# A change to a kernel

A Trainium2 kernel in raw Bass. Each change is traced through the code before it is run; then its result is given, and at the end why.

## The inputs

From the reference program:

~~~python
kernel_name = 'mk_xattn_ffn_d1_seqx_r2_bac3b0'
~~~

The reference program's inputs, by name, type and shape:

~~~text
x: float32 [8, 512, 512]
ctx_1024: float32 [8, 512, 512]
L0_xattn_W_proj: float32 [512, 512]
L0_xattn_b_proj: float32 [512]
L0_ffn_wf: float32 [512, 512]
L0_ffn_uf: float32 [512, 512]
L0_ffn_bf: float32 [512]
L0_ffn_wi: float32 [512, 512]
L0_ffn_ui: float32 [512, 512]
L0_ffn_bi: float32 [512]
L0_ffn_wc: float32 [512, 512]
L0_ffn_uc: float32 [512, 512]
L0_ffn_bc: float32 [512]
L0_ffn_wo: float32 [512, 512]
L0_ffn_uo: float32 [512, 512]
L0_ffn_bo: float32 [512]
L0_ffn_in_c: float32 [512]
~~~

## The kernel

This version passes the check below. Parts that the changes do not touch are left out, as marked.

~~~python
from contextlib import ExitStack
import concourse.bass as bass
from concourse import mybir
F32 = mybir.dt.float32
F32R = mybir.dt.float32r
ALU = mybir.AluOpType
ACT = mybir.ActivationFunctionType
P = 128
HEAD = 32
HPG = P // HEAD
WINDOW = 64
KEYS = P + 2 * WINDOW
EPS = 1e-5
NEG = -3.0e38
DMA = 16
def bass_xattn_ffn(nc, x, x_t, ctx_rows, ctx_t, w_proj, b_proj, w_gates, u_gates, biases, w_out, u_out, b_out, in_c,
                   out, x1_dram, x2_dram, x2t_dram, recip_dram):
    B, T, D = x.shape
    TT = T // P
    G = D // P
    SCALE = float(HEAD) ** -0.5
    NG = 3
    UNITS = NG * G
    TILES = B * TT
    SLOTS = TILES * G
    ALL_UNITS = B * UNITS
    KSTEPS = 2 * G
    KEY0 = [max(P * t - WINDOW, 0) for t in range(TT)]
    SEEN = [min(P * (t + 1) + WINDOW, T) - KEY0[t] for t in range(TT)]
    MASK0 = [WINDOW + KEY0[t] - (P * t - WINDOW) for t in range(TT)]
    MASKW = KEYS + 2 * WINDOW
    HALF_SEES = [[slice(max(P * t + WINDOW * (a - 1), 0) - KEY0[t], min(P * t + WINDOW * (a + 2), T) - KEY0[t])
                  for a in range(2)] for t in range(TT)]
    OWN0 = [P * t - KEY0[t] for t in range(TT)]
    BLK = 32
    SIDES = []
# ... lines 37 to 42 left out
    SIDE_Q = [slice(WINDOW if t == 0 else 0, WINDOW if t == TT - 1 else P) for t in range(TT)]
    FIRST_CELL = G * TT + 3
    OWN_BANKS = FIRST_CELL + 1
    WHOLE = OWN_BANKS // G
    SENT = 2 * TT + 1
    FIRST_TWO = G * SENT
    TURNED_X = SENT + 2
    XR = 4
    PAIR = 2
    MOVED = [j for j in range(SENT - 1, TILES) if j % TT < TT - 1]
    def moved(n):
        return sum(j < n for j in MOVED)
    def moves_landed(n):
        return DMA * (P // BLK) * moved(n)
    def by_tensor(n):
        return n - moved(n)
    def split_by(n):
        return max([j + 1 for j in range(n) if j not in MOVED], default=0)
    chunks = [(gt, u, k) for gt in range(NG) for u in (1, 0) for k in range(0, G, PAIR)]
    NCH = len(chunks)
# ... lines 63 to 66 left out
    state_read = max(j for j, (_, part) in enumerate(cell_order) if part >= G)
    orders = [[(u, k) for u in range(UNITS) for k in range(G)]] + [cell_order] * (B - 1)
    first_of = [{u: min(j for j, (v, _) in enumerate(o) if v == u) for u in range(UNITS)} for o in orders]
    last_of = [{u: max(j for j, (v, _) in enumerate(o) if v == u) for u in range(UNITS)} for o in orders]
    products = [(b, j) for b in range(B) for j in range(len(orders[b]))]
    PER_SLOT = [len(o) // (TT * G) for o in orders]
    def v_loads(i):
        if G * i >= OWN_BANKS:
            return 1 + (i % TT > 0) + (i % TT < TT - 1)
        return 2
    steps = []
    cells_done = 0
    gates_due = []
    renewals = []
    late = []
    def cells(n):
        nonlocal cells_done
        for b, j in products[cells_done:cells_done + n]:
            u, _ = orders[b][j]
            steps.append(("cell", (b, j)))
            if j == last_of[b][u]:
                steps.append(("gate", UNITS * b + u))
                gates_due.append((cells_done + products[cells_done:].index((b, j)), ("blend", UNITS * b + u)))
            if b > 0 and j == state_read:
                renewals.extend(("state", G * b + m) for m in range(G - 1))
        cells_done += min(n, len(products) - cells_done)
    def gates(ago=0):
        steps.extend(late)
        late.clear()
        while gates_due and cells_done - gates_due[0][0] > ago:
            _, (kind, unit) = gates_due.pop(0)
            steps.append((kind, unit))
            b, u = unit // UNITS, unit % UNITS
            if u == UNITS - 1 or (b == 0 and u % NG == NG - 1):
                late.append(("state", G * b + u // NG))
    def renew():
        steps.extend(renewals)
        renewals.clear()
    def tile_steps(kind, i):
        if 0 <= i < TILES:
            steps.append((kind, i))
    steps += [("load_x", 0), ("load_k", 0), ("load_x", 1), ("load_v", 0), ("load_x", 2)]
    steps += [("load_k", 1), ("load_v", 1)]
    steps += [("ln1", 0), ("ln1b", 0), ("bias", 0), ("query", 0), ("query_out", 0)]
    steps += [("score", 0), ("ln1", 1), ("score", 1), ("exp", 0), ("recip", 0)]
    SPLIT_AT = {1: [0], 2: [1], G: [2, 3], 2 * G: [4, 5, 6], 3 * G: [7, 8, 9], 4 * G: [10, 11]}
    LOAD_AT = {0: [0, 1, 2], 1: [3], G - 1: [4], G: [5], G + 2: [6], G + 3: [7], 2 * G + 2: [8], 2 * G + 3: [9],
               3 * G: [10], 3 * G + 1: [11]}
    STATE_CHUNKS = [max(c for c in range(NCH) if chunks[c][:2] == (gt, 1)) for gt in range(NG)]
    row_at = {G + 1: 0, 3 * G + 1: 1, 4 * G + 1: 2}
    n = 0
    while cells_done < len(products):
# ... lines 119 to 124 left out
                tile_steps("ln1", i + 2)
# ... lines 126 to 207 left out
            tile_steps("ln1", i + 2)
# ... lines 209 to 233 left out
        if n - 1 in row_at:
            steps.append(("column_sum", row_at[n - 1]))
        if s == 2:
            steps.extend(("rest", c) for c in SPLIT_AT.get(n - 2, [])[2:3])
        if n + 1 < SLOTS:
            steps.append(("recip", n + 1))
            if n + 1 >= OWN_BANKS:
                steps.append(("sides", n + 1))
        if s == 0:
            tile_steps("ln1b", i + 1)
            steps.extend(("rest", c) for c in SPLIT_AT.get(n, [])[0:1])
            tile_steps("bias", i + 1)
            if not early:
# ... lines 247 to 257 left out
                tile_steps("ln1", i + 2)
# ... lines 259 to 283 left out
    RING = 8
# ... lines 285 to 291 left out
    HALF = D // 2
    H_RING = 6
    with ExitStack() as ctx:
        def sb(name, shape, dt):
            return ctx.enter_context(nc.sbuf_tensor(name, shape, dt))
        def pb(name):
            return ctx.enter_context(nc.psum_tensor(name, [P, 512], F32))
        def sem(name):
            return ctx.enter_context(nc.semaphore(name))
        gate_w = sb("gate_w", [P, NG, 2, 2, G, D], F32R)
        state = sb("state", [P, G, T], F32)
        with nc.sbuf_tensor("early_w", [P, 2 * G, D], F32) as early_w:
            raw_w = [early_w[:, k:k + PAIR, :] for k in range(0, 2 * G, PAIR)]
        RAW = len(raw_w)
        x2t_odd = sb("x2t_odd", [P, 2, G, T], F32R)
        x2t_even = sb("x2t_even", [P, 2, G, T], F32R)
        x2t = [x2t_even, x2t_odd]
        state_hi = sb("state_hi", [P, G, T], F32R)
        state_lo = sb("state_lo", [P, G, T], F32R)
        proj_w = sb("proj_w", [P, 2, G, D], F32R)
        wp = state
        xr = sb("xr", [P, XR, D], F32)
        tile_row = sb("tile_row", [P, D], F32)
        xn = x2 = tile_row
        attn = tile_row[:, :].rearrange("p (g q) -> p g q", g=G)
        queries = sb("queries", [P, G, P], F32)
        keys = sb("keys", [P, 2, G, KEYS], F32)
        values = sb("values", [P, 2, 2, D], F32)
        probs = sb("probs", [P, 2, HPG, KEYS], F32)
        probs_t = sb("probs_t", [P, 2 * HPG, P], F32)
        recip = sb("recip", [P, G, P], F32)
# ... lines 323 to 328 left out
        mask = sb("mask", [P, MASKW], F32)
        ident = sb("ident", [P, P], F32)
# ... lines 331 to 335 left out
        MEAN, RSTD = HPG * G, HPG * G + 6
# ... lines 337 to 349 left out
        ps_a = [pb(f"ps_a{h}") for h in range(HPG)]
        ps_v = pb("ps_v")
        ps_m = pb("ps_m")
        ps_g = [pb("ps_g0"), pb("ps_g1")]
        x_in = [sem(f"x_in{r}") for r in range(XR)]
        k_in = [sem("k_in0"), sem("k_in1")]
        v_in = [sem("v_in0"), sem("v_in1")]
# ... lines 357 to 360 left out
        recip_sent = sem("recip_sent"); recip_in = sem("recip_in")
        xt_in = sem("xt_in"); norm_in = sem("norm_in"); x2_sent = sem("x2_sent"); x2_moved = sem("x2_moved")
        raw_in = sem("raw_in"); bo_in = sem("bo_in")
        x2t_in = {b: sem(f"x2t_in{b}") for b in range(B - 2)}
        x1_in = [sem(f"x1_in{r}") for r in range(X1_RING)]
        stored = [sem(f"stored{r}") for r in range(H_RING)]
        consts = sem("consts"); rstd1 = sem("rstd1"); rstd2 = sem("rstd2"); xr_ready = sem("xr_ready")
        inv = sem("inv"); w_lo = sem("w_lo"); summed = sem("summed")
        attn_split = sem("attn_split"); wp_lo = sem("wp_lo")
        stat1 = sem("stat1"); aggr1 = sem("aggr1"); var1 = sem("var1"); ln1 = sem("ln1")
        centred = sem("centred")
        masked = sem("masked"); inverted = sem("inverted"); inv_turned = sem("inv_turned"); padded = sem("padded"); banks_zero = sem("banks_zero"); turned_b = sem("turned_b"); cleared = sem("cleared")
        attn_t = sem("attn_t"); x1_done = sem("x1_done")
# ... lines 374 to 391 left out
        base = state
# ... lines 393 to 396 left out
        h_ring += [xr[:, r, :] for r in range(XR)]
        x2t_home = {B - 1: x2t[(B - 1) % 2], B - 2: x2t[B % 2]}
        for r, b in enumerate(range(B - 3, 1, -1)):
            x2t_home[b] = gate_w[:, 1 + r // 2, r % 2]
        x2t_home[1] = x2t_home[B - 1]
        x2t_home[0] = x2t_home[B - 2]
        ps_turn = [ps_g[0] if n < OWN_BANKS else ps_a[n % 2 if n >= FIRST_TWO else 0] for n in range(SLOTS)]
        sides_t = keys[:, 1].rearrange("p g k -> p (g k)").rearrange("p (h q) -> p h q", q=P)
        own_home = [probs_t[:, 0:HPG] if n < FIRST_TWO or n % 2 == 0 else probs_t[:, HPG:2 * HPG] for n in range(SLOTS)]
        side_home = [sides_t[:, HPG * (n % 2):HPG * (n % 2) + HPG] if n >= FIRST_TWO else probs_t[:, HPG:2 * HPG]
                     for n in range(SLOTS)]
        score_at = [KEYS * (n % 2) if n >= FIRST_TWO + 2 else 0 for n in range(SLOTS)]
        key_home = [i % 2 if i < SENT else 0 for i in range(TILES)]
        ps_ring = ps_a + [ps_v, ps_m] + ps_g
        block = ctx.enter_context(nc.Block())
        def need(eng, s, n):
            if n > 0:
                eng.wait_ge(s, n)
        @block.sync
        def _(sp):
# ... lines 417 to 420 left out
            x_cols = x_t.rearrange("b (g p) k -> b p g k", p=P)
            def load_x1(first, last):
                for o in range(first, last):
                    b, t = outs[o]
                    sp.dma_start(x1_ring[o % X1_RING], x1_rows[TT * b + t]).then_inc(x1_in[o % X1_RING], DMA)
            for kind, i in steps:
# ... lines 427 to 431 left out
                if kind == "load_k":
                    need(sp, scored, G * (i if i >= SENT else i - 1))
                    sp.dma_start(keys[:, key_home[i], :, 0:SEEN[t]], k_cols[b, :, :, KEY0[t]:KEY0[t] + SEEN[t]])\
                      .then_inc(k_in[key_home[i]], DMA)
                if kind == "load_v":
                    need(sp, valued, G * (i - 1))
                    own = P * t if G * i >= OWN_BANKS else KEY0[t]
                    sp.dma_start(values[:, i % 2, 0], ctx_rows[b, own:own + P, :]).then_inc(v_in[i % 2], DMA)
                    if G * i < OWN_BANKS:
                        sp.dma_start(values[0:SEEN[t] - P, i % 2, 1], ctx_rows[b, own + P:own + SEEN[t], :])\
                          .then_inc(v_in[i % 2], DMA)
                    if G * i >= OWN_BANKS and t > 0:
                        sp.dma_start(values[0:WINDOW, i % 2, 1], ctx_rows[b, own - WINDOW:own, :])\
                          .then_inc(v_in[i % 2], DMA)
                    if G * i >= OWN_BANKS and t < TT - 1:
                        sp.dma_start(values[WINDOW:P, i % 2, 1], ctx_rows[b, own + P:own + P + WINDOW, :])\
                          .then_inc(v_in[i % 2], DMA)
                if kind == "load_wp":
                    sp.dma_start(wp[:, :, :], w_proj.rearrange("(k p) n -> p k n", p=P)).then_inc(wp_in, DMA)
                if kind == "load_w":
                    gt, u, k = chunks[i]
                    rows = (u_gates if u else w_gates)[gt][k * P:(k + PAIR) * P, :]
                    need(sp, w_lo, PAIR * (i - RAW + 1))
                    sp.dma_start(raw_w[i % RAW], rows.rearrange("(k p) n -> p k n", p=P)).then_inc(w_in[i], DMA)
                if kind == ("stat2" if i in MOVED else "ln2b"):
                    sp.wait_ge(x1_done, i + 1)
# ... lines 458 to 506 left out
            def reload(b):
                for part in range(2):
                    sp.dma_start(x2t_home[b][:, part].bitcast(F32), x2t_dram[b, :, part]).then_inc(x2t_in[b], DMA)
# ... lines 510 to 537 left out
            for r in range(H_RING):
                sp.wait_ge(stored[r], DMA * (len(range(r, len(outs), H_RING)) + (r == last % H_RING)))
        @block.gpsimd
        def _(pool):
            pool.memset(ident[:, :], 0.0).then_inc(consts, 1)
            pool.memset(mask[:, :], 0.0).then_inc(consts, 1)
            pool.memset(half[:, :], -0.5).then_inc(consts, 1)
            pool.wait_ge(consts, 3)
            pool.affine_select(out=ident[:, :], in_=ident[:, :], compare_op=ALU.not_equal, fill=1.0,
                               base=0, pattern=[[-1, P]], channel_multiplier=1).then_inc(consts, 1)
            pool.affine_select(out=mask[:, :], in_=mask[:, :], compare_op=ALU.is_ge, fill=NEG,
                               base=-WINDOW, pattern=[[1, MASKW]], channel_multiplier=-1).then_inc(consts, 1)
            pool.wait_ge(consts, 5)
            pool.affine_select(out=mask[:, :], in_=mask[:, :], compare_op=ALU.is_ge, fill=NEG,
                               base=3 * WINDOW, pattern=[[-1, MASKW]], channel_multiplier=1).then_inc(consts, 1)
            for kind, i in steps:
                if kind == "ln1":
                    pool.wait_ge(var1, i + 1)
                    pool.tensor_tensor(rs1[:, i % 2:i % 2 + 1], ve1[:, i % 2:i % 2 + 1], half[:, :], ALU.pow)\
                        .then_inc(rstd1, 1)
                if kind == "bias":
                    if i < TURNED_X:
                        pool.wait_ge(ln1, i + 1)
                    else:
                        pool.wait_ge(stat1, i + 1)
                    if i == 0:
                        pool.wait_ge(bp_in, DMA)
                    pool.tensor_tensor(xr[:, i % XR, :], xr[:, i % XR, :], bp_row[:, :], ALU.add).then_inc(xr_ready, 1)
                if kind == "rest":
                    gt, u, k0 = chunks[i]
                    for k in range(k0, k0 + PAIR):
                        pool.wait_ge(w_hi, PAIR * i + k - k0 + 1)
                        pool.tensor_tensor(gate_w[:, gt, u, 1, k, :], raw_w[i % RAW][:, k - k0, :],
                                           gate_w[:, gt, u, 0, k, :].bitcast(F32), ALU.subtract).then_inc(w_lo, 1)
                if kind == "split_proj":
                    for k in range(i, i + PAIR):
                        pool.wait_ge(wp_hi, k + 1)
                        pool.tensor_tensor(proj_w[:, 1, k, :], wp[:, k, :], proj_w[:, 0, k, :].bitcast(F32),
                                           ALU.subtract).then_inc(wp_lo, 1)
# ... lines 577 to 587 left out
                if kind == "stat2":
                    pool.wait_ge(var2, i + 1)
                    pool.tensor_tensor(rs2[:, i % 2:i % 2 + 1], ve2[:, i % 2:i % 2 + 1], half[:, :], ALU.pow)\
                        .then_inc(rstd2, 1)
            for o in range(len(outs) - 1):
                pool.wait_ge(tanhed, o + 1)
                pool.wait_ge(x1_in[o % X1_RING], DMA * (o // X1_RING + 1))
                row = h_ring[o % H_RING]
                pool.tensor_tensor(row, row, x1_ring[o % X1_RING], ALU.add).then_inc(summed, 1)
        @block.tensor
        def _(pe):
            def product(ps, lhs, rhs, start, stop):
                pe.matmul(ps, lhs[0], rhs[0], start=start, stop=False)
                pe.matmul(ps, lhs[0], rhs[1], start=False, stop=False)
                return pe.matmul(ps, lhs[1], rhs[0], start=False, stop=stop)
            def keep_busy(times):
                for _ in range(times):
                    pe.transpose(ps_v[:, 0:P], ident[:, :], ident[:, :])
            pe.wait_ge(consts, 4)
            keep_busy(16)
            for kind, i in steps:
                if (kind, i) == ("score", 0):
# ... lines 610 to 612 left out
                if kind == "query":
                    pe.wait_ge(ln1, i + 1)
                    need(pe, q_ready, i)
                    if i > SENT:
# ... lines 617 to 619 left out
                    for g in range(G):
                        mm = pe.transpose(ps_m[:, g * P:(g + 1) * P], xn[:, g * P:(g + 1) * P], ident[:, :])
                    mm.then_inc(q_turned, 1)
                if kind == "score":
                    tile, g = i // G, i % G
                    if g == 0:
                        pe.wait_ge(k_in[key_home[tile]], DMA * key_home[:tile + 1].count(key_home[tile]))
                        pe.wait_ge(q_ready, tile + 1)
                    if i >= FIRST_TWO + 2:
                        pe.wait_ge(masked, HPG * (i - i % 2))
                        pe.wait_ge(turned_a, i - i % 2)
                    else:
                        need(pe, masked, HPG * i)
                        if i - 2 >= OWN_BANKS:
                            pe.wait_ge(turned_a, i - 1)
                    if i == 0:
                        pe.wait_ge(banks_zero, HPG)
                    for a in range(2):
                        q, k = slice(WINDOW * a, WINDOW * (a + 1)), HALF_SEES[tile % TT][a]
                        for h in range(HPG):
                            rows = slice(HEAD * h, HEAD * (h + 1))
                            mm = pe.matmul(ps_a[h][q, score_at[i] + k.start:score_at[i] + k.stop], queries[rows, g, q],
                                           keys[rows, key_home[tile], g, k], start=True, stop=True)
                    mm.then_inc(scored, 1)
                if kind == "turn":
                    own = OWN0[i // G % TT]
                    if i < OWN_BANKS:
                        need(pe, turned_a, i)
                        need(pe, turned_b, i)
                        for c in range(2):
                            some = min(SEEN[i // G % TT] - c * P, P)
                            for h in range(HPG):
                                pe.wait_ge(expd, HPG * i + h + 1)
                                mm = pe.transpose(ps_g[c][0:some, h * P:(h + 1) * P],
                                                  probs[:, i % 2, h, c * P:c * P + some], ident[:, :])
                            mm.then_inc((turned, turned_2)[c], 1)
                        continue
                    if i >= FIRST_TWO:
                        pe.wait_ge(masked, HPG * (i - i % 2 + 2))
                    else:
                        pe.wait_ge(masked, HPG * (i + 1) + 1)
                    for h in range(HPG):
                        pe.wait_ge(expd, HPG * i + h + 1)
                        mm = pe.transpose(ps_turn[i][:, h * P:(h + 1) * P], probs[:, i % 2, h, own:own + P], ident[:, :])
                    mm.then_inc(turned, 1)
                if kind == "value":
                    tile, g = i // G, i % G
                    pe.wait_ge(turned_a, i + 1)
                    pe.wait_ge(turned_b, i + 1)
                    if g == 0:
                        pe.wait_ge(v_in[tile % 2], DMA * sum(v_loads(j) for j in range(tile % 2, tile + 1, 2)))
                        need(pe, attn_t, tile)
                    if i < OWN_BANKS:
                        for c in range(2):
                            some = min(SEEN[tile % TT] - c * P, P)
                            for h in range(HPG):
                                d = slice(g * P + HEAD * h, g * P + HEAD * (h + 1))
                                mm = pe.matmul(ps_v[HEAD * h:HEAD * (h + 1), g * P:(g + 1) * P],
                                               values[0:some, tile % 2, c, d], probs_t[0:some, HPG * c + h, :],
                                               start=(c == 0), stop=(c == 1))
                        mm.then_inc(valued, 1)
                        continue
                    for h in range(HPG):
                        d = slice(g * P + HEAD * h, g * P + HEAD * (h + 1))
                        pe.matmul(ps_v[HEAD * h:HEAD * (h + 1), g * P:(g + 1) * P], values[:, tile % 2, 0, d],
                                  own_home[i][:, h, :], start=True, stop=False)
                    side = SIDE_Q[tile % TT]
                    for h in range(HPG):
                        d = slice(g * P + HEAD * h, g * P + HEAD * (h + 1))
                        mm = pe.matmul(ps_v[HEAD * h:HEAD * (h + 1), g * P + side.start:g * P + side.stop],
                                       values[:, tile % 2, 1, d], side_home[i][:, h, side],
                                       start=False, stop=True)
                    mm.then_inc(valued, 1)
                if kind == "row":
                    pe.wait_ge(c0_lo, 1)
                    pe.wait_ge(w_lo, PAIR * (STATE_CHUNKS[i] + 1))
                    pe.wait_ge(q_ready, min(n for n in row_at if row_at[n] == i) // G + 2)
                    for k in range(G):
                        for part in range(2):
                            mm = pe.matmul(ps_m[0:HEAD, :], c0_cols[:, k, :], gate_w[:, i, 1, part, k, :],
                                           start=(k == 0 and part == 0), stop=(k == G - 1 and part == 1))
                    mm.then_inc(row_done, 1)
                if kind == "spread":
                    pe.wait_ge(inv, G * (i + 1))
# ... lines 704 to 788 left out
        def _(act):
# ... lines 790 to 793 left out
            for kind, i in steps:
# ... lines 795 to 801 left out
                    act.wait_ge(c0_zero, 1)
                    act.activation(c0_cols[:, :, 0], c0[:, :], ACT.Copy).then_inc(c0_hi, 1)
                if kind == "exp":
                    need(act, inverted, i - 2 * G + 1)
                    for h in range(HPG):
                        act.wait_ge(masked, HPG * i + h + 1)
                        row = probs[:, i % 2, h, 0:SEEN[i // G % TT]]
                        act.activation(row, row, ACT.Exp, bias=rowmin[:, i % 2, h:h + 1], scale=-1.0,
                                       accum_out=rowsum[:, i // G % 2, i % G, h:h + 1]).then_inc(expd, 1)
                if kind == "turn":
                    act.wait_ge(turned, i + 1)
                    need(act, valued, i - i % 2 if i >= FIRST_TWO else i)
                    act.activation(own_home[i], ps_turn[i][:, :].rearrange("p (a q) -> p a q", a=HPG), ACT.Copy)\
# ... lines 815 to 818 left out
                if kind == "halves":
                    act.wait_ge(attn_t, i + 1)
                    need(act, projected, i)
                    act.activation(attn_hi[:, :, :], attn if i < SENT else recip[:, :, :], ACT.Copy).then_inc(attn_round, 1)
                if kind == "split_proj":
                    if i == 0:
# ... lines 825 to 878 left out
        def _(dve):
# ... lines 880 to 883 left out
            for kind, i in steps:
# ... lines 885 to 893 left out
                if kind == "ln1b":
# ... lines 895 to 903 left out
                    dve.tensor_scalar(xn[:, :], xr[:, i % XR, :], mv1[:, r, 0:1], rs1[:, r:r + 1],
                                      ALU.subtract, ALU.mult).then_inc(ln1, 1)
                if kind == "query_norm":
                    mean, rstd = [norm_rows[:, a, :].unsqueeze(1).to_broadcast([P, G, P]) for a in range(2)]
                    dve.wait_ge(xt_in, DMA * (i - TURNED_X + 1))
                    dve.wait_ge(norm_in, 2 * DMA * (i - TURNED_X + 1))
                    dve.tensor_tensor(queries[:, :, :], queries[:, :, :], mean, ALU.subtract).then_inc(centred, 1)
                    dve.wait_ge(centred, i - TURNED_X + 1)
                    dve.tensor_tensor(queries[:, :, :], queries[:, :, :], rstd, ALU.mult).then_inc(q_ready, 1)
                if kind == "score":
                    t = i // G % TT
                    dve.wait_ge(scored, i + 2 - i % 2 if i >= FIRST_TWO + 2 else i + 1)
                    need(dve, expd, HPG * (i - 1))
                    if i - 2 >= OWN_BANKS:
                        dve.wait_ge(turned_b, i - 1)
                    for h in range(HPG):
                        dve.tensor_tensor_reduce(probs[:, i % 2, h, 0:SEEN[t]],
                                                 ps_a[h][:, score_at[i]:score_at[i] + SEEN[t]],
                                                 mask[:, MASK0[t]:MASK0[t] + SEEN[t]], -SCALE, -NEG, ALU.add, ALU.min,
                                                 rowmin[:, i % 2, h:h + 1]).then_inc(masked, 1)
                if kind == "recip":
                    r, g = i // G % 2, i % G
                    dve.wait_ge(expd, HPG * (i + 1))
                    if i == 0:
                        dve.wait_ge(padded, 1)
                    need(dve, inv, min(i - G + 1, G * SENT))
                    need(dve, inv_turned, i // G - SENT)
                    dve.reciprocal(inv_rows[:, :, g], rowsum[:, r, g, :]).then_inc(inverted, 1)
                if kind == "send":
                    dve.wait_ge(inverted, G * (i + 1))
                    need(dve, recip_sent, DMA * (i - SENT))
                    dve.wait_ge(rstd1, min(i + 3, TILES))
                    dve.transpose(invsum_t[:, :], invsum[:, :]).then_inc(inv_turned, 1)
                if kind == "turn" and i < OWN_BANKS:
                    some = min(SEEN[i // G % TT] - P, P)
                    dve.wait_ge(turned_2, i + 1)
                    need(dve, valued, i)
                    dve.tensor_copy(probs_t[0:some, HPG:2 * HPG, :],
                                    ps_g[1][0:some, :].rearrange("p (a q) -> p a q", a=HPG)).then_inc(turned_b, 1)
                if kind == "sides":
                    dve.wait_ge(expd, HPG * (i + 1))
                    dve.wait_ge(valued, i - i % 2 if i >= FIRST_TWO else i)
                    if i == OWN_BANKS:
                        dve.memset(side_home[i], 0.0).then_inc(cleared, 1)
                        dve.wait_ge(cleared, 1)
                    if i == FIRST_TWO:
                        dve.memset(sides_t, 0.0).then_inc(cleared, 1)
                        dve.wait_ge(cleared, 2)
                    for queries_of, keys_of, col in SIDES[i // G % TT]:
                        q = slice(BLK * queries_of, BLK * (queries_of + 1))
                        turn = dve.transpose(side_home[i][BLK * keys_of:BLK * (keys_of + 1), :, q],
                                             probs[q, i % 2, :, col:col + BLK])
                    turn.then_inc(turned_b, 1)
                if kind == "mult":
                    dve.wait_ge(valued, G * (i + 1))
                    if i < SENT:
                        dve.wait_ge(recip_out, i + 1)
                        dve.tensor_tensor(tile_row[:, :], ps_v[:, :], tile_row[:, :], ALU.mult).then_inc(attn_t, 1)
                    else:
                        dve.wait_ge(recip_in, DMA * (i - SENT + 1))
                        dve.tensor_tensor(recip_row, ps_v[:, :], recip_row, ALU.mult).then_inc(attn_t, 1)
                if kind == "resid":
                    row = xr[:, i % XR, :]
                    dve.wait_ge(projected, i + 1)
                    dve.wait_ge(xr_ready, i + 1)
                    dve.tensor_tensor(row, ps_m[:, :], row, ALU.add).then_inc(x1_done, 1)
                if kind == "stat2":
                    r = i % 2
# ... lines 972 to 1093 left out
def kernel(x, ctx_1024, L0_xattn_W_proj, L0_xattn_b_proj, L0_ffn_wf, L0_ffn_uf, L0_ffn_bf, L0_ffn_wi,
# ... lines 1095 to 1098 left out
    def transposed(a):
        return np.ascontiguousarray(np.swapaxes(np.asarray(a), -1, -2))
    def columns(a):
        return np.ascontiguousarray(np.asarray(a).reshape(-1, P).T)
# ... lines 1103 to 1113 left out
    d = {n: nc.dram_tensor(n, a.shape, mybir.dt.from_np(a.dtype), kind="ExternalInput").ap()
         for n, a in arrays.items()}
    out = nc.dram_tensor("out", arrays["x"].shape, F32, kind="ExternalOutput").ap()
    x1_dram = nc.dram_tensor("x1_dram", arrays["x"].shape, F32, kind="Internal").ap()
    B, T, D = arrays["x"].shape
    x2_dram = nc.dram_tensor("x2_dram", (B * T // P, P, D), F32, kind="Internal").ap()
    recip_dram = nc.dram_tensor("recip_dram", (B * T // P, HEAD, P), F32, kind="Internal").ap()
    x2t_dram = nc.dram_tensor("x2t_dram", (B, P, 2, D // P, T), F32, kind="Internal").ap()
# ... lines 1122 to 1128 left out
~~~

## The check

Each version is built for the chip and then run in the instruction-level simulator with its race detector on. The run must end, and the outputs must be finite and agree with the reference within bounds. A version can fail by a data race, a semaphore race, a deadlock, NaN or inf, wrong values, a read of memory that it has not written, or a refusal by the build. The simulator fills memory that was never written with NaN and refuses most reads of bytes that still belong to an earlier tile.

## Change 1, to the kernel above

~~~diff
--- before.py
+++ after.py
@@ -70,10 +70,17 @@
     last_of = [{u: max(j for j, (v, _) in enumerate(o) if v == u) for u in range(UNITS)} for o in orders]
     products = [(b, j) for b in range(B) for j in range(len(orders[b]))]
     PER_SLOT = [len(o) // (TT * G) for o in orders]
+    SIDE_HALVES = [[a for a in range(2) if (t > 0, t < TT - 1)[a]] for t in range(TT)]
+    SIDE_COL = [[0, OWN0[t] + P] for t in range(TT)]
+    ROW = P + WINDOW
+    def wrapped(i):
+        return i < SENT and len(SIDE_HALVES[i % TT]) == 2
+    def row_cols(n, h):
+        if wrapped(n // G):
+            return slice(WINDOW, KEYS) if h % 2 == 0 else slice(0, ROW)
+        return slice(0, SEEN[n // G % TT])
     def v_loads(i):
-        if G * i >= OWN_BANKS:
-            return 1 + (i % TT > 0) + (i % TT < TT - 1)
-        return 2
+        return 1 + len(SIDE_HALVES[i % TT])
     steps = []
     cells_done = 0
     gates_due = []
@@ -108,7 +115,7 @@
     steps += [("load_x", 0), ("load_k", 0), ("load_x", 1), ("load_v", 0), ("load_x", 2)]
     steps += [("load_k", 1), ("load_v", 1)]
     steps += [("ln1", 0), ("ln1b", 0), ("bias", 0), ("query", 0), ("query_out", 0)]
-    steps += [("score", 0), ("ln1", 1), ("score", 1), ("exp", 0), ("recip", 0)]
+    steps += [("score", 0), ("ln1", 1), ("score", 1), ("exp", 0), ("recip", 0), ("wrap_mask", 0)]
     SPLIT_AT = {1: [0], 2: [1], G: [2, 3], 2 * G: [4, 5, 6], 3 * G: [7, 8, 9], 4 * G: [10, 11]}
     LOAD_AT = {0: [0, 1, 2], 1: [3], G - 1: [4], G: [5], G + 2: [6], G + 3: [7], 2 * G + 2: [8], 2 * G + 3: [9],
                3 * G: [10], 3 * G + 1: [11]}
@@ -237,7 +244,7 @@
             steps.extend(("rest", c) for c in SPLIT_AT.get(n - 2, [])[2:3])
         if n + 1 < SLOTS:
             steps.append(("recip", n + 1))
-            if n + 1 >= OWN_BANKS:
+            if n + 1 >= FIRST_TWO:
                 steps.append(("sides", n + 1))
         if s == 0:
             tile_steps("ln1b", i + 1)
@@ -306,6 +313,9 @@
         x2t_odd = sb("x2t_odd", [P, 2, G, T], F32R)
         x2t_even = sb("x2t_even", [P, 2, G, T], F32R)
         x2t = [x2t_even, x2t_odd]
+        with nc.sbuf_tensor("early_rows", [P, 2 * G, D], F32) as early_rows:
+            wrap_mask = early_rows[:, G - 2, 0:KEYS]
+            right_v = [early_rows[:, G - 1, :], early_rows[:, 2 * G - 1, :]]
         state_hi = sb("state_hi", [P, G, T], F32R)
         state_lo = sb("state_lo", [P, G, T], F32R)
         proj_w = sb("proj_w", [P, 2, G, D], F32R)
@@ -364,6 +374,7 @@
         x2t_in = {b: sem(f"x2t_in{b}") for b in range(B - 2)}
         x1_in = [sem(f"x1_in{r}") for r in range(X1_RING)]
         stored = [sem(f"stored{r}") for r in range(H_RING)]
+        wrap_consts = sem("wrap_consts")
         consts = sem("consts"); rstd1 = sem("rstd1"); rstd2 = sem("rstd2"); xr_ready = sem("xr_ready")
         inv = sem("inv"); w_lo = sem("w_lo"); summed = sem("summed")
         attn_split = sem("attn_split"); wp_lo = sem("wp_lo")
@@ -400,11 +411,22 @@
             x2t_home[b] = gate_w[:, 1 + r // 2, r % 2]
         x2t_home[1] = x2t_home[B - 1]
         x2t_home[0] = x2t_home[B - 2]
+        ps_sides = [ps_g[1] if n < OWN_BANKS else ps_a[1] for n in range(FIRST_TWO)]
+        turned_sides = probs_t[:, HPG:2 * HPG, :].rearrange("p a q -> p (a q)")
+        prob_rows = [probs[:, r].rearrange("p h k -> p (h k)") for r in range(2)]
+        def side_values(i, a):
+            return right_v[i % 2] if wrapped(i) and a == 1 else values[:, i % 2, 1]
+        def side_of(i, h, a):
+            if wrapped(i // G):
+                rows = slice(WINDOW * (h % PAIR), WINDOW * (h % PAIR + 1))
+                at = P * (h // PAIR) + WINDOW * a
+            else:
+                rows, at = slice(0, WINDOW), WINDOW * h
+            return rows, slice(at, at + WINDOW)
         ps_turn = [ps_g[0] if n < OWN_BANKS else ps_a[n % 2 if n >= FIRST_TWO else 0] for n in range(SLOTS)]
         sides_t = keys[:, 1].rearrange("p g k -> p (g k)").rearrange("p (h q) -> p h q", q=P)
         own_home = [probs_t[:, 0:HPG] if n < FIRST_TWO or n % 2 == 0 else probs_t[:, HPG:2 * HPG] for n in range(SLOTS)]
-        side_home = [sides_t[:, HPG * (n % 2):HPG * (n % 2) + HPG] if n >= FIRST_TWO else probs_t[:, HPG:2 * HPG]
-                     for n in range(SLOTS)]
+        side_home = [sides_t[:, HPG * (n % 2):HPG * (n % 2) + HPG] for n in range(SLOTS)]
         score_at = [KEYS * (n % 2) if n >= FIRST_TWO + 2 else 0 for n in range(SLOTS)]
         key_home = [i % 2 if i < SENT else 0 for i in range(TILES)]
         ps_ring = ps_a + [ps_v, ps_m] + ps_g
@@ -435,15 +457,21 @@
                       .then_inc(k_in[key_home[i]], DMA)
                 if kind == "load_v":
                     need(sp, valued, G * (i - 1))
-                    own = P * t if G * i >= OWN_BANKS else KEY0[t]
+                    own = P * t
                     sp.dma_start(values[:, i % 2, 0], ctx_rows[b, own:own + P, :]).then_inc(v_in[i % 2], DMA)
-                    if G * i < OWN_BANKS:
-                        sp.dma_start(values[0:SEEN[t] - P, i % 2, 1], ctx_rows[b, own + P:own + SEEN[t], :])\
-                          .then_inc(v_in[i % 2], DMA)
-                    if G * i >= OWN_BANKS and t > 0:
+                    if i < SENT:
+                        for a in SIDE_HALVES[t]:
+                            first = KEY0[t] + SIDE_COL[t][a]
+                            rows = ctx_rows[b, first:first + WINDOW, :]
+                            if wrapped(i):
+                                sp.dma_start(side_values(i, a), rows.unsqueeze(0).to_broadcast([PAIR, WINDOW, D]))\
+                                  .then_inc(v_in[i % 2], DMA)
+                            else:
+                                sp.dma_start(values[0:WINDOW, i % 2, 1], rows).then_inc(v_in[i % 2], DMA)
+                    if i >= SENT and t > 0:
                         sp.dma_start(values[0:WINDOW, i % 2, 1], ctx_rows[b, own - WINDOW:own, :])\
                           .then_inc(v_in[i % 2], DMA)
-                    if G * i >= OWN_BANKS and t < TT - 1:
+                    if i >= SENT and t < TT - 1:
                         sp.dma_start(values[WINDOW:P, i % 2, 1], ctx_rows[b, own + P:own + P + WINDOW, :])\
                           .then_inc(v_in[i % 2], DMA)
                 if kind == "load_wp":
@@ -551,6 +579,22 @@
             pool.affine_select(out=mask[:, :], in_=mask[:, :], compare_op=ALU.is_ge, fill=NEG,
                                base=3 * WINDOW, pattern=[[-1, MASKW]], channel_multiplier=1).then_inc(consts, 1)
             for kind, i in steps:
+                if kind == "wrap_mask":
+                    sides = wrap_mask.rearrange("p (b c) -> p b c", c=WINDOW)[:, 0:4:3, :]
+                    own = wrap_mask[:, WINDOW:WINDOW + P]
+                    pool.memset(wrap_mask, 0.0).then_inc(wrap_consts, 1)
+                    pool.wait_ge(wrap_consts, 1)
+                    pool.affine_select(out=sides[0:WINDOW], in_=sides[0:WINDOW], compare_op=ALU.is_ge, fill=NEG,
+                                       base=0, pattern=[[0, 2], [1, WINDOW]], channel_multiplier=-1).then_inc(wrap_consts, 1)
+                    pool.wait_ge(wrap_consts, 2)
+                    pool.affine_select(out=sides[WINDOW:P], in_=sides[WINDOW:P], compare_op=ALU.is_ge, fill=NEG,
+                                       base=0, pattern=[[0, 2], [-1, WINDOW]], channel_multiplier=1).then_inc(wrap_consts, 1)
+                    pool.wait_ge(wrap_consts, 3)
+                    pool.affine_select(out=own, in_=own, compare_op=ALU.is_ge, fill=NEG,
+                                       base=WINDOW, pattern=[[1, P]], channel_multiplier=-1).then_inc(wrap_consts, 1)
+                    pool.wait_ge(wrap_consts, 4)
+                    pool.affine_select(out=own, in_=own, compare_op=ALU.is_ge, fill=NEG,
+                                       base=WINDOW, pattern=[[-1, P]], channel_multiplier=1).then_inc(wrap_consts, 1)
                 if kind == "ln1":
                     pool.wait_ge(var1, i + 1)
                     pool.tensor_tensor(rs1[:, i % 2:i % 2 + 1], ve1[:, i % 2:i % 2 + 1], half[:, :], ALU.pow)\
@@ -600,6 +644,38 @@
                 pe.matmul(ps, lhs[0], rhs[0], start=start, stop=False)
                 pe.matmul(ps, lhs[0], rhs[1], start=False, stop=False)
                 return pe.matmul(ps, lhs[1], rhs[0], start=False, stop=stop)
+            def turn_sides(i):
+                t = i // G % TT
+                if wrapped(i // G):
+                    for h in range(0, HPG, PAIR):
+                        at = KEYS * h + ROW
+                        mm = pe.transpose(ps_sides[i][:, WINDOW * h:WINDOW * h + P], prob_rows[i % 2][:, at:at + P], ident[:, :])
+                else:
+                    a = SIDE_HALVES[t][0]
+                    q, k = slice(WINDOW * a, WINDOW * (a + 1)), slice(SIDE_COL[t][a], SIDE_COL[t][a] + WINDOW)
+                    for h in range(HPG):
+                        mm = pe.transpose(ps_sides[i][0:WINDOW, WINDOW * h:WINDOW * (h + 1)], probs[q, i % 2, h, k], ident[q, q])
+                mm.then_inc(turned_2, 1)
+            def score_wrapped(i):
+                tile, g = i // G, i % G
+                for a in range(2):
+                    q = slice(WINDOW * a, WINDOW * (a + 1))
+                    for part in range(2):
+                        for h in range(HPG):
+                            rows = slice(HEAD * h, HEAD * (h + 1))
+                            whole = h % 2 != a
+                            if whole and part == 0:
+                                to, k = slice(0, ROW), slice(OWN0[tile % TT] - WINDOW * (1 - a), OWN0[tile % TT] + P + WINDOW * a)
+                            elif not whole and part == 0:
+                                to, k = slice(WINDOW * a, WINDOW * a + P), slice(OWN0[tile % TT], OWN0[tile % TT] + P)
+                            elif not whole:
+                                to = slice(P * (1 - a), P * (1 - a) + WINDOW)
+                                k = slice(SIDE_COL[tile % TT][a], SIDE_COL[tile % TT][a] + WINDOW)
+                            else:
+                                continue
+                            mm = pe.matmul(ps_a[h][q, to], queries[rows, g, q], keys[rows, key_home[tile], g, k],
+                                           start=True, stop=True)
+                mm.then_inc(scored, 1)
             def keep_busy(times):
                 for _ in range(times):
                     pe.transpose(ps_v[:, 0:P], ident[:, :], ident[:, :])
@@ -632,6 +708,10 @@
                         need(pe, masked, HPG * i)
                         if i - 2 >= OWN_BANKS:
                             pe.wait_ge(turned_a, i - 1)
+                            pe.wait_ge(turned_b, i - 1)
+                    if wrapped(tile):
+                        score_wrapped(i)
+                        continue
                     if i == 0:
                         pe.wait_ge(banks_zero, HPG)
                     for a in range(2):
@@ -646,22 +726,16 @@
                     if i < OWN_BANKS:
                         need(pe, turned_a, i)
                         need(pe, turned_b, i)
-                        for c in range(2):
-                            some = min(SEEN[i // G % TT] - c * P, P)
-                            for h in range(HPG):
-                                pe.wait_ge(expd, HPG * i + h + 1)
-                                mm = pe.transpose(ps_g[c][0:some, h * P:(h + 1) * P],
-                                                  probs[:, i % 2, h, c * P:c * P + some], ident[:, :])
-                            mm.then_inc((turned, turned_2)[c], 1)
-                        continue
-                    if i >= FIRST_TWO:
+                    elif i >= FIRST_TWO:
                         pe.wait_ge(masked, HPG * (i - i % 2 + 2))
                     else:
-                        pe.wait_ge(masked, HPG * (i + 1) + 1)
+                        pe.wait_ge(masked, HPG * (i + 1) + 2)
                     for h in range(HPG):
                         pe.wait_ge(expd, HPG * i + h + 1)
                         mm = pe.transpose(ps_turn[i][:, h * P:(h + 1) * P], probs[:, i % 2, h, own:own + P], ident[:, :])
                     mm.then_inc(turned, 1)
+                    if i < FIRST_TWO:
+                        turn_sides(i)
                 if kind == "value":
                     tile, g = i // G, i % G
                     pe.wait_ge(turned_a, i + 1)
@@ -669,20 +743,20 @@
                     if g == 0:
                         pe.wait_ge(v_in[tile % 2], DMA * sum(v_loads(j) for j in range(tile % 2, tile + 1, 2)))
                         need(pe, attn_t, tile)
-                    if i < OWN_BANKS:
-                        for c in range(2):
-                            some = min(SEEN[tile % TT] - c * P, P)
-                            for h in range(HPG):
-                                d = slice(g * P + HEAD * h, g * P + HEAD * (h + 1))
-                                mm = pe.matmul(ps_v[HEAD * h:HEAD * (h + 1), g * P:(g + 1) * P],
-                                               values[0:some, tile % 2, c, d], probs_t[0:some, HPG * c + h, :],
-                                               start=(c == 0), stop=(c == 1))
-                        mm.then_inc(valued, 1)
-                        continue
                     for h in range(HPG):
                         d = slice(g * P + HEAD * h, g * P + HEAD * (h + 1))
                         pe.matmul(ps_v[HEAD * h:HEAD * (h + 1), g * P:(g + 1) * P], values[:, tile % 2, 0, d],
                                   own_home[i][:, h, :], start=True, stop=False)
+                    if i < FIRST_TWO:
+                        for a in SIDE_HALVES[tile % TT]:
+                            q = slice(g * P + WINDOW * a, g * P + WINDOW * (a + 1))
+                            for h in range(HPG):
+                                d = slice(g * P + HEAD * h, g * P + HEAD * (h + 1))
+                                rows, cols = side_of(i, h, a)
+                                mm = pe.matmul(ps_v[HEAD * h:HEAD * (h + 1), q], side_values(tile, a)[rows, d],
+                                               turned_sides[rows, cols], start=False, stop=(a == SIDE_HALVES[tile % TT][-1]))
+                        mm.then_inc(valued, 1)
+                        continue
                     side = SIDE_Q[tile % TT]
                     for h in range(HPG):
                         d = slice(g * P + HEAD * h, g * P + HEAD * (h + 1))
@@ -805,7 +879,7 @@
                     need(act, inverted, i - 2 * G + 1)
                     for h in range(HPG):
                         act.wait_ge(masked, HPG * i + h + 1)
-                        row = probs[:, i % 2, h, 0:SEEN[i // G % TT]]
+                        row = probs[:, i % 2, h, row_cols(i, h)]
                         act.activation(row, row, ACT.Exp, bias=rowmin[:, i % 2, h:h + 1], scale=-1.0,
                                        accum_out=rowsum[:, i // G % 2, i % G, h:h + 1]).then_inc(expd, 1)
                 if kind == "turn":
@@ -916,10 +990,16 @@
                     need(dve, expd, HPG * (i - 1))
                     if i - 2 >= OWN_BANKS:
                         dve.wait_ge(turned_b, i - 1)
+                    if wrapped(i // G):
+                        dve.wait_ge(wrap_consts, 5)
                     for h in range(HPG):
-                        dve.tensor_tensor_reduce(probs[:, i % 2, h, 0:SEEN[t]],
-                                                 ps_a[h][:, score_at[i]:score_at[i] + SEEN[t]],
-                                                 mask[:, MASK0[t]:MASK0[t] + SEEN[t]], -SCALE, -NEG, ALU.add, ALU.min,
+                        if wrapped(i // G):
+                            seen, masks = ROW, wrap_mask[:, row_cols(i, h)]
+                        else:
+                            seen, masks = SEEN[t], mask[:, MASK0[t]:MASK0[t] + SEEN[t]]
+                        dve.tensor_tensor_reduce(probs[:, i % 2, h, row_cols(i, h)],
+                                                 ps_a[h][:, score_at[i]:score_at[i] + seen],
+                                                 masks, -SCALE, -NEG, ALU.add, ALU.min,
                                                  rowmin[:, i % 2, h:h + 1]).then_inc(masked, 1)
                 if kind == "recip":
                     r, g = i // G % 2, i % G
@@ -934,21 +1014,17 @@
                     need(dve, recip_sent, DMA * (i - SENT))
                     dve.wait_ge(rstd1, min(i + 3, TILES))
                     dve.transpose(invsum_t[:, :], invsum[:, :]).then_inc(inv_turned, 1)
-                if kind == "turn" and i < OWN_BANKS:
-                    some = min(SEEN[i // G % TT] - P, P)
+                if kind == "turn" and i < FIRST_TWO:
+                    rows = slice(0, P) if wrapped(i // G) else slice(0, WINDOW)
                     dve.wait_ge(turned_2, i + 1)
                     need(dve, valued, i)
-                    dve.tensor_copy(probs_t[0:some, HPG:2 * HPG, :],
-                                    ps_g[1][0:some, :].rearrange("p (a q) -> p a q", a=HPG)).then_inc(turned_b, 1)
+                    dve.tensor_copy(turned_sides[rows, 0:HPG * WINDOW], ps_sides[i][rows, 0:HPG * WINDOW]).then_inc(turned_b, 1)
                 if kind == "sides":
                     dve.wait_ge(expd, HPG * (i + 1))
                     dve.wait_ge(valued, i - i % 2 if i >= FIRST_TWO else i)
-                    if i == OWN_BANKS:
-                        dve.memset(side_home[i], 0.0).then_inc(cleared, 1)
-                        dve.wait_ge(cleared, 1)
                     if i == FIRST_TWO:
                         dve.memset(sides_t, 0.0).then_inc(cleared, 1)
-                        dve.wait_ge(cleared, 2)
+                        dve.wait_ge(cleared, 1)
                     for queries_of, keys_of, col in SIDES[i // G % TT]:
                         q = slice(BLK * queries_of, BLK * (queries_of + 1))
                         turn = dve.transpose(side_home[i][BLK * keys_of:BLK * (keys_of + 1), :, q],
~~~

### Trace

1. The diff, hunk by hunk.
- Helpers SIDE_HALVES, SIDE_COL, ROW, `wrapped`, `row_cols`; `v_loads` becomes one formula.
- A step ("wrap_mask", 0) is added; ("sides", n+1) now starts at FIRST_TWO.
- `early_rows`, allocated and freed before `state_hi`, gives `wrap_mask` and two `right_v` rows. Semaphore `wrap_consts` is new.
- `ps_sides` (ps_g[1], then ps_a[1]), `turned_sides` (probs_t[:, 4:8]), `prob_rows`, `side_values`, `side_of`; `side_home` is always in sides_t.
- SP: load_v. Pool: five mask instructions. PE: `turn_sides`, `score_wrapped`, the score, turn and value branches.
- ACT: exp columns. DVE: mask columns, copy of sides for i < FIRST_TWO, `cleared` count.

2. Numbers. D = 512 from the 512-column banks, so G = 4. `x2t_home[b] = gate_w[:, 1 + r // 2, r % 2]` stands in for a [P, 2, G, T] tensor, which implies T = 512 and TT = 4. Then SENT = 9, FIRST_TWO = 36, OWN_BANKS = 20. SEEN is 192, 256, 256, 192; OWN0 is 0, 64, 64, 64. Wrapped tiles are 1, 2, 5, 6 (slots 4-11 and 20-27).

3. Do scores and masks agree in column layout? Even h, a = 0: own keys to columns 0:128, then `to` = 128:192 from keys 0:64 (left). Even h, a = 1: one matmul, keys 64:256, giving own then right. Odd h, a = 0: keys 0:192, giving left then own. Odd h, a = 1: own to 64:192, right to 0:64. So even heads hold [own, side] and odd heads [side, own], with all 192 columns written for both halves. `row_cols` puts them at 64:256 and 0:192, so own keys always land at 64:192, which the own transpose reads.

4. Mask values. The old mask allows key minus query in [-64, 64]. Own: `base=WINDOW`, +j-p and -j+p: the same band. Left side, p < 64: key = c-64, allowed when c-p >= 0; matches. Right side, p = 64+p': key = 128+c, allowed when c <= p'. The code has `base=0` on `sides[WINDOW:P]`, right if the channel index counts from the operand's first partition. An absolute index would let every right key through. The Trainium skill does not say; the operand-relative count is the natural one, and this stays a risk. The slice `0:4:3` picks blocks 0 and 3, disjoint from own columns 64:192.

5. `wrap_consts`: memset 1, selects to 5, each dependent one behind a wait. DVE waits 5 at every wrapped score. The Pool step stands in the preamble, ahead of score 4. No cycle.

6. Side transposes, wrapped: `at = KEYS * h + ROW` for h = 0 is 192:320 of the flattened row, which is head 0's 192:256 and head 1's 0:64. Output rows 0:64 are head 0 and 64:128 head 1; columns are 128 queries. h = 2 goes to columns 128:256. `side_of` reads rows 64*(h%2), columns 128*(h//2)+64a. Consistent. Never-written parts of probs (even heads' 0:64) are not read. All four `expd` waits precede in the own loop.

7. Non-wrapped, t = 0: a = 1, queries 64:128, columns 128:192, `ident[q, q]` on partitions 64:128, output [64, 64] at columns 64h. For t = 3: a = 0, columns 0:64. DVE copies `[0:64, 0:256]`; the value matmul reads rows 0:64 at 64h. All written.

8. Value loads. Tile 0: two DMAs, v_loads 2. Tile 1: own, left, right, giving 3. Tile 9: still 3 through `i >= SENT`. The wait sums equal parities, so v_in agrees. The right rows are `KEY0 + 192`, replicated on both 64-row halves because odd heads contract on partitions 64:128. Is a [128, 512] destination against a [2, 64, 512] source legal? Element order and count agree, and a DMA source may repeat by the Trainium skill's DMA page. Whether the builder demands equal ranks is not shown; a second risk. Reuse waits `valued, G * (i - 1)`, after tile i-2.

9. PSUM accumulation in ps_v: own matmul for h, `start=True`, sets columns gP:(g+1)P in quadrant h; sides add with `start=False` to half of those columns. As the Trainium skill's PSUM page states, `start` clears the bank's `has_written` bits, not its data, in the written quadrants only, so heads do not disturb one another; earlier g groups are complete. Row tile 0 or 64 goes with h%2, so two different half-row tiles never target one quadrant. The missing stop on half 0 has no hardware effect by that page.

10. ps_a[1] for slots 20-35. Turn i waits `masked, HPG * (i + 1) + 2`, so heads 0 and 1 of slot i+1 have been read out of ps_a[0] and ps_a[1]. Overwrite: score i waits turned_a and the added turned_b at i-1, covering slot i-2. Score 22 needs 21; score 37 needs 36, which covers slot 35's sides; score 38 follows it on PE. Turn 20 comes after score 21, so score 21 needs nothing.

11. turned_b order. Slots 0-35 increment once in DVE's turn, 36 on in sides. Sides 36 waits `valued` 36, hence value 35, hence turned_b 36: turn 35 must stand before it in the shared step list. Any other order would already have hung. For slots 20-35, DVE's turn i comes after its score i+1, because PE's turn i waited on that already. No cycle is introduced.

12. `turned_sides` overwrite: DVE waits `valued, i`, so value i-1 is done. Slot 37 reuses the same bytes as own_home behind `valued` 36. sides_t over keys[:, 1]: home 1 was last read for tile 7 (slots 28-31), well behind valued 36. `cleared` now reaches 1 and is waited at 1; other waiters are in no printed line.

13. Stale PSUM for non-wrapped scores: tile 3 leaves [64:128, 0:64] unwritten by a = 1. Those cells hold finite zeros or earlier scores, and the mask covers them. Slots 36 on still rely on the banks zeroed at the start or finite leftovers.

14. Aliasing. early_rows is 16 KiB, exactly state_hi plus state_lo. wrap_mask is state_hi row 2, right_v[0] state_hi row 3, right_v[1] state_lo row 3. Cells of batch 0 start at about slot 19, three per slot, and ("state", m) follows unit 3m+2: m = 2 near slot 31, m = 3 near slot 35. The last wrap_mask read is score 27, the last right_v read value 27. State writes follow blends that depend on later PE products, which completes the order. The state writer's lines are left out, as is any earlier use of state_hi or state_lo.

15. Weighing. Layout, counts, bank handovers and slot changes all close. What remains is the relative channel index (F), the DMA's unequal ranks (H), and unseen users of state_hi (B). The riskiest new access is the side transpose into ps_a[1] for slots 20-35, closed by `pe.wait_ge(masked, HPG * (i + 1) + 2)` and `pe.wait_ge(turned_b, i - 1)`. The forecast is a pass.

Verdict before the run: it passes the check (chance of passing: 79 in 100).

### Result

The version passed the check. It also gave the right result on a Trainium2 chip.

## Why change 1 passed

A near version failed with a data race:

~~~text
RaceCondition: Serialization hazard (Pool instruction with Q7 core 0 reading SBUF partitions 64-79 then Pool instruction with Q7 core 4 reading SBUF partitions 64-79): the earlier instruction is Pool instruction #18 and engine Pool is only synchronized with Pool instructions through #16 when the current instruction issues; two Q7 cores both reading, or both writing, the same 16 SBUF partitions at the same time can corrupt data and hang the Pool engine (seen on trn2 hardware). Make the Pool engine wait for the earlier instruction's completion before it issues the current one.
Earlier instruction:
[cut]
~~~

From that version to this one:

~~~diff
--- before.py
+++ after.py
@@ -587,6 +587,8 @@
                     pool.affine_select(out=sides[0:WINDOW], in_=sides[0:WINDOW], compare_op=ALU.is_ge, fill=NEG,
                                        base=0, pattern=[[0, 2], [1, WINDOW]], channel_multiplier=-1).then_inc(wrap_consts, 1)
+                    pool.wait_ge(wrap_consts, 2)
                     pool.affine_select(out=sides[WINDOW:P], in_=sides[WINDOW:P], compare_op=ALU.is_ge, fill=NEG,
                                        base=0, pattern=[[0, 2], [-1, WINDOW]], channel_multiplier=1).then_inc(wrap_consts, 1)
+                    pool.wait_ge(wrap_consts, 3)
                     pool.affine_select(out=own, in_=own, compare_op=ALU.is_ge, fill=NEG,
                                        base=WINDOW, pattern=[[1, P]], channel_multiplier=-1).then_inc(wrap_consts, 1)
@@ -753,5 +755,5 @@
                                 rows, cols = side_of(i, h, a)
                                 mm = pe.matmul(ps_v[HEAD * h:HEAD * (h + 1), q], side_values(tile, a)[rows, d],
-                                               turned_sides[rows, cols], start=False, stop=True)
+                                               turned_sides[rows, cols], start=False, stop=(a == SIDE_HALVES[tile % TT][-1]))
                         mm.then_inc(valued, 1)
                         continue
~~~

The easiest place to break is the Pool sequence under `wrap_mask`. The select on `sides[WINDOW:P]` starts at partition 64, so its Q7 core 0 handles partitions 64-79. The following select on `own` starts at partition 0, so there core 4 handles 64-79. Their columns are disjoint, so no data dependency calls for a wait. The rule comes from the message: two Q7 cores that both read, or both write, the same 16 partitions at once can corrupt data and hang Pool. The skill's GPSIMD page adds that consecutive Pool instructions are no barrier between cores.

`pool.wait_ge(wrap_consts, 3)` holds the `own` select until the memset and both side selects have completed. The near version lacked it. Its message names core 0 then core 4 on partitions 64-79, with Pool synchronized only through #16 while #18 was the earlier one. Likely #16 is the memset, #18 the `sides[WINDOW:P]` select, and the `own` select the current instruction.

The added wait for 2 separates two selects on disjoint partition halves; the wait for 3 alone would cover the named pair (not run). The last select stands behind the wait for 4. The changed `stop` flag is not in the message.

The trace in hindsight. The forecast was right, but the decisive hazard was missed. Step 5 says "each dependent one behind a wait". That is true, yet the wait for 3 guards no dependency: step 4 itself found the columns disjoint.

Step 6 is false in "Never-written parts of probs (even heads' 0:64)": slots 0-3 write columns 0:192 of every head. Step 9 is false in "two different half-row tiles never target one quadrant": in quadrant 1, tile 0 uses rows 0:64 and tile 1 rows 64:128.

The right result settles step 4's doubt about the channel index and step 8's about the DMA's ranks. Step 11's "Any other order would already have hung" does not follow: before the change DVE raised slot 35's `turned_b` in `sides` 35 and had no turn step for that slot, so a later turn 35 need not have hung. Step 14's slots for cells and state writes, and step 11's step order, rested on left-out lines. Step 2's T was inferred.

To carry over. When consecutive Pool instructions start at different partitions, map each Q7 core from its operand's start partition and check for a completion wait wherever two cores meet on the same 16 partitions, even if the columns are disjoint.
